# A change to a kernel

A Trainium2 kernel in raw Bass. Each change is traced through the code before it is run; then its result is given, and at the end why.

## The inputs

From the reference program:

~~~python
kernel_name = 'mk_gnn_ffn_d1_gnn_r8_6ff0ff'
~~~

The reference program's inputs, by name, type and shape:

~~~text
x: float32 [6250, 512]
src: int32 [100000]
dst: int32 [100000]
edge_attr_8: float32 [100000, 8]
L0_gnn_W: float32 [512, 512]
L0_gnn_b: float32 [512]
L0_gnn_w_att_src: float32 [8, 64]
L0_gnn_w_att_dst: float32 [8, 64]
L0_ffn_Wa: float32 [3, 160, 160]
L0_ffn_ba: float32 [3, 160]
L0_ffn_Ws: float32 [3, 160, 160]
L0_ffn_bs: float32 [3, 160]
~~~

## The kernel

This version passes the check below. Parts that the changes do not touch are left out, as marked.

~~~python
from contextlib import ExitStack
import concourse.bass as bass
import numpy as np
from concourse import mybir
F32 = mybir.dt.float32
I32 = mybir.dt.int32
BF16 = mybir.dt.bfloat16
ALU = mybir.AluOpType
ACT = mybir.ActivationFunctionType
AX = mybir.AxisListType.X
P = 128
N, D, HEADS, E = 6250, 512, 8, 100000
# ... lines 13 to 15 left out
NODE_TILES = -(-N // P)
NODES = NODE_TILES * P
ROWS = NODES + P
NOWHERE = NODES
DC = D // P
ROW = D + HEADS
GROUP = 6
GROUPS = -(-E // (P * GROUP))
EDGE_TILES = GROUPS * GROUP
TINY = 1e-30
FAR = 1 << 20
LOWEST = -3e38
SAFE_WIDTH = 64.0
RMAX = bass.bass_isa.ReduceOp.max
GE = 160
REM = GE - P
# ... lines 32 to 38 stand in the diff
CHUNKS = NODE_TILES // CHUNK
def turns(eng, total):
    for n in range(4):
        yield n, n % 2
    with eng.Fori(2, total // 2) as i:
        yield 2 * i, 0
        yield 2 * i + 1, 1
    if total % 2:
        yield total - 1, 0
def reused(turn, slots=2):
    return not (isinstance(turn, int) and turn < slots)
def dma_count(turn, slot, slots=2):
    if isinstance(turn, int):
        return 16 * ((turn - slot) // slots + 1)
    return (turn - slot) * (16 // slots) + 16
def wait_alone(eng, semaphore, value, went_on):
    eng.wait_ge(semaphore, value)
    eng.sem_inc(went_on, 1)
def edge_turns(eng):
    yield 0
    with eng.Fori(1, EDGE_TILES) as n:
        yield n
def split3(eng_wait, d, whole, hi, mid, lo, rest):
    nc_vector, wait = eng_wait
    nc_vector.tensor_copy(hi, whole).then_inc(d["hi"], 1)
    wait(d["hi"], 1)
    nc_vector.tensor_tensor(rest, whole, hi, ALU.subtract).then_inc(d["rest"], 1)
    wait(d["rest"], 1)
    nc_vector.tensor_copy(mid, rest).then_inc(d["mid"], 1)
    wait(d["mid"], 1)
    nc_vector.tensor_tensor(rest, rest, mid, ALU.subtract).then_inc(d["rest"], 1)
    wait(d["rest"], 2)
    nc_vector.tensor_copy(lo, rest).then_inc(d["lo"], 1)
def project(nc, top, banks, t, keep):
    with ExitStack() as ctx:
        def sb(name, shape, dt=F32):
            return ctx.enter_context(nc.sbuf_tensor(name, shape, dt))
        def sem(name):
            return top.enter_context(nc.semaphore(name))
# ... lines 78 to 86 left out
        zeros = sb("zeros", [P, ROW])
# ... lines 88 to 91 left out
        mean_var = sb("mean_var", [P, 2, 2])
        var_eps = sb("var_eps", [P, 2, 1])
        std = sb("std", [P, 2, 1])
        rstd = sb("rstd", [P, 2, 1])
# ... lines 96 to 104 left out
        s_dve_on = sem("dve_went_on")
# ... lines 106 to 114 left out
        parts = {k: sem("bias_" + k) for k in ("hi", "rest", "mid", "lo")}
        CONSTS = 6 * 16
        last = NODE_TILES - 1
        with nc.Block() as block:
            @block.sync
            def _(sp):
                def store(n, s):
                    sp.wait_ge(s_esrc, n + 1)
                    sp.dma_start(t["h"][bass.ds(n * P, P), :], hrow[:, s, :]).then_inc(s_out[s], 16)
                def load(n, s):
                    if reused(n):
                        sp.wait_ge(s_xn, n - 1)
                    sp.dma_start(xt[:, s, :], t["x"][bass.ds(n * P, P), :]).then_inc(s_x[s], 16)
                load(0, 0)
                load(1, 1)
                sp.dma_start(keep["ident"][:, :], t["ident"]).then_inc(s_const, 16)
# ... lines 131 to 136 left out
                for table in (t["h"], t["agg"]):
                    sp.dma_start(table[NODES:ROWS, :], zeros[:, :]).then_inc(s_ztab, 16)
                for n, s in turns(sp, NODE_TILES):
# ... lines 140 to 143 left out
                    sp.dma_start(t["agg"][bass.ds(n * P, P), :], zeros[:, :]).then_inc(s_ztab, 16)
# ... lines 145 to 149 left out
                sp.wait_ge(s_ztab, 16 * (NODE_TILES + 2))
            @block.gpsimd
            def _(pool):
                nc.gpsimd.memset(zeros[:, :], 0.0).then_inc(s_zero, 1)
# ... lines 154 to 162 left out
            def _(dve):
                def normalise(n, s):
                    dve.wait_ge(s_x[s], dma_count(n, s))
                    nc.vector.bn_stats(stats[:, s, :], xt[:, s, :]).then_inc(s_stats, 1)
                    wait_alone(dve, s_stats, n + 1, s_dve_on)
                    nc.vector.bn_aggr(mean_var[:, s, :], stats[:, s, :]).then_inc(s_mv, 1)
# ... lines 169 to 171 left out
                    nc.vector.tensor_scalar_add(var_eps[:, s, :], mean_var[:, s, 1:2], EPS).then_inc(s_ve, 1)
                    dve.wait_ge(s_std, n + 1)
                    nc.vector.reciprocal(rstd[:, s, :], std[:, s, :]).then_inc(s_rstd, 1)
# ... lines 175 to 177 left out
                    nc.vector.tensor_scalar(xn[:, s, :], xt[:, s, :], mean_var[:, s, 0:1], rstd[:, s, :],
                                            ALU.subtract, ALU.mult).then_inc(s_xn, 1)
                def scores(n, s):
# ... lines 181 to 192 left out
                    nc.vector.tensor_reduce(hrow[:, s, D:ROW], prod_src[:, :].rearrange("p (h d) -> p h d", h=HEADS),
                                            AX, ALU.add).then_inc(s_esrc, 1)
                    dve.wait_ge(s_pdst, n + 1)
                    nc.vector.tensor_reduce(keep["edst"][:, bass.ds(n * HEADS, HEADS)],
                                            prod_dst[:, s, :].rearrange("p (h d) -> p h d", h=HEADS), AX,
                                            ALU.add).then_inc(s_edst, 1)
                dve.wait_ge(s_const, CONSTS)
                split3((nc.vector, dve.wait_ge), parts, bias3[:, :], bias_part[0][:, :], bias_part[1][:, :],
                       bias_part[2][:, :], bias_rest[:, :])
                dve.wait_ge(parts["lo"], 1)
                nc.vector.tensor_scalar(bias_sum[0][:, :], bias_part[0][:, :], pick3[:, 0:1], None, ALU.mult
                                        ).then_inc(s_bias, 1)
                for i in (1, 2):
                    dve.wait_ge(s_bias, i)
                    nc.vector.scalar_tensor_tensor(bias_sum[i][:, :], bias_part[i][:, :], pick3[:, i:i + 1],
                                                   bias_sum[i - 1][:, :], ALU.mult, ALU.add).then_inc(s_bias, 1)
# ... lines 209 to 215 left out
            def _(pe):
                def gemm(n, s):
# ... lines 218 to 221 left out
                    for c in range(DC):
                        mm = nc.tensor.matmul(ps_h[s][:, :], xnT[:, s, c * P:(c + 1) * P], wt[:, c, :],
                                              start=False, stop=(c == DC - 1))
                    mm.then_inc(s_h, 1)
                def transpose(n, s):
                    pe.wait_ge(s_xn, n + 1)
                    if reused(n):
                        pe.wait_ge(s_xnT, n - 1)
                    for c in range(DC):
                        tr = nc.tensor.transpose(ps_t[s][:, c * P:(c + 1) * P], xn[:, s, c * P:(c + 1) * P],
                                                 keep["ident"][:, :])
                    tr.then_inc(s_tr, 1)
# ... lines 234 to 242 left out
            def _(act):
# ... lines 244 to 248 left out
                def sqrt(n, s):
                    act.wait_ge(s_ve, n + 1)
                    if reused(n):
                        act.wait_ge(s_rstd, n - 1)
                    nc.scalar.activation(std[:, s, :], var_eps[:, s, :], ACT.Sqrt).then_inc(s_std, 1)
# ... lines 254 to 272 left out
def attend_any(nc, top, banks, t, keep):
    with ExitStack() as ctx:
        def sb(name, shape, dt=F32):
            return ctx.enter_context(nc.sbuf_tensor(name, shape, dt))
        def sem(name):
            return ctx.enter_context(nc.semaphore(name))
        before = sb("before", [P, P])
# ... lines 280 to 308 left out
        sums, weights = banks[3], banks[4]
# ... lines 310 to 430 left out
                    nc.tensor.transpose(wide_t[:, 0:P], dst_wide[:, :], keep["ident"][:, :]
                                        ).then_inc(done["dstT"], 1)
# ... lines 433 to 442 left out
def finish(nc, top, banks, t, keep):
    with ExitStack() as ctx:
        def sb(name, shape, dt=F32):
            return ctx.enter_context(nc.sbuf_tensor(name, shape, dt))
        def sem(name):
            return top.enter_context(nc.semaphore(name))
        C = CHUNK
        w1 = sb("w1", [FEATS, 5, P])
        w2 = sb("w2", [P, 13, P])
        w3 = sb("w3", [P, 5, 8])
        b2 = sb("b2", [P, 5])
        b3 = sb("b3", [P, 8])
        countdown = sb("countdown", [P, 64])
        digits = sb("digits", [P, 16])
        x = sb("fx", [P, 2, C, D])
        agg = sb("fagg", [P, 2, C, ROW])
        y = sb("fy", [P, C, D])
        res = sb("fres", [P, 2, C, D])
        wsum = sb("fwsum", [P, C, HEADS])
        rsum = sb("frsum", [P, C, HEADS])
# ... lines 463 to 465 left out
        std = sb("fstd", [P, C])
        rstd = sb("frstd", [P, C])
        hits = sb("fhits", [P, C, 64])
        best = sb("fbest", [P, C, 4])
        first = sb("ffirst", [P, C, 4])
        feats = sb("ffeats", [P, C, FEATS])
        flags = sb("fflags", [P, C, 3])
        marked = sb("fmarked", [P, C, 4])
        featsT = sb("ffeatsT", [FEATS, C * P])
        h1 = sb("fh1", [P, 5, C * P])
        h2 = sb("fh2", [P, 5, C * P])
# ... lines 477 to 488 left out
        s_w = sem("mlp_weights_loaded")
        s_in = [sem("fin_loaded0"), sem("fin_loaded1")]
# ... lines 491 to 495 left out
        def chunks(eng):
            yield 0, 0, C
            yield 1, 1, C
            with eng.Fori(1, CHUNKS // 2) as i:
                yield 2 * i, 0, C
                yield 2 * i + 1, 1, C
            yield CHUNKS, 0, NODE_TILES - CHUNKS * C
        def vec_relu(k):
            return k % 2 == 1
        with nc.Block() as block:
            @block.sync
            def _(sp):
                for name, tile in (("w1", w1), ("w2", w2), ("w3", w3), ("b2", b2), ("b3", b3),
                                   ("countdown", countdown), ("digits", digits)):
                    dst = tile[:, :, :] if len(tile.shape) == 3 else tile[:, :]
                    sp.dma_start(dst, t[name]).then_inc(s_w, 16)
                for c, s, k in chunks(sp):
                    if reused(c):
                        sp.wait_ge(d["x1"], c - 1)
                    rows = bass.ds(c * (C * P), k * P)
# ... lines 516 to 556 left out
            def _(pe):
                pe.wait_ge(s_w, 7 * 16)
                for c, s, k in chunks(pe):
# ... lines 560 to 574 left out
                    for g in range(4):
                        bank = rot[(5 + g) % 6]
# ... lines 577 to 579 left out
                    bank = rot[9 % 6]
# ... lines 581 to 600 left out
                    def need(name, per=1):
                        dve.wait_ge(d[name], per * (c + 1))
# ... lines 603 to 608 left out
                    done("wsum", nc.vector.tensor_scalar_max(wsum[:, 0:k, :], ak[:, :, D:ROW], TINY))
# ... lines 610 to 618 left out
                    done("x1", nc.vector.tensor_tensor(xk, xk, ak[:, :, 0:D], ALU.add))
# ... lines 620 to 643 left out
                    done("best", nc.vector.tensor_reduce(
                        best[:, 0:k, :], hits[:, 0:k, :].rearrange("p k (f j) -> p k f j", j=16), AX, ALU.max))
                    need("best")
                    done("first", nc.vector.tensor_scalar(first[:, 0:k, :], best[:, 0:k, :], -1.0, 16.0,
                                                          ALU.mult, ALU.add))
# ... lines 649 to 670 left out
                        nc.vector.tensor_scalar_max(h1[:, g, 0:w], rot[g][:, 0:w], 0.0).then_inc(d["h1"], 1)
# ... lines 672 to 721 left out
def prepare(nc, top, banks, t, keep):
    with ExitStack() as ctx:
        def sb(name, shape, dt=F32):
            return ctx.enter_context(nc.sbuf_tensor(name, shape, dt))
        def sem(name):
            return top.enter_context(nc.semaphore(name))
# ... lines 728 to 730 left out
        spread = sb("spread", [P, 2 * GROUPS + 2 * HEADS])
# ... lines 732 to 750 left out
        parts = {k: sem("shifts_" + k) for k in ("hi", "rest", "mid", "lo")}
# ... lines 752 to 834 left out
def attend_windows(nc, top, banks, t, keep):
    with ExitStack() as ctx:
        def sb(name, shape, dt=F32):
            return ctx.enter_context(nc.sbuf_tensor(name, shape, dt))
        def sem(name):
            return top.enter_context(nc.semaphore(name))
        S3 = 3
        ident16 = sb("ident16", [P, P], BF16)
# ... lines 843 to 861 left out
        weights = banks[3]
# ... lines 863 to 866 left out
        s_i16 = sem("ident16_set")
# ... lines 868 to 890 left out
        with nc.Block() as block:
            @block.sync
            def _(sp):
                sp.dma_start(node_no[:, :], t["node_no"]).then_inc(s_no, 16)
                for g, s in rounds(sp, 0):
# ... lines 896 to 898 left out
                    sp.dma_start(window[:, s, :], t["shifts"][bass.ds(base, P), :]).then_inc(s_win[s], 48)
            @block.gpsimd
            def _(pool):
# ... lines 902 to 910 left out
                def put(g, s):
# ... lines 912 to 917 left out
                    pool.indirect_dma_start(
                        out=t["agg"][:, :], out_offset=bass.IndirectOffsetOnAxis(ap=put_idx[:, s, :], axis=0),
                        in_=summed[:, s, :], in_offset=None, bounds_check=ROWS - 1, oob_is_err=False,
                        compute_op=ALU.add).then_inc(s_put[s], 48)
# ... lines 922 to 927 left out
            def _(dve):
# ... lines 929 to 935 left out
                def scores(g, s):
                    dve.wait_ge(s_g[s], filled(g, s, 16 * GROUP))
                    dve.wait_ge(d["edge_dst"], g + 1)
                    nc.vector.tensor_reduce(
                        at_dst[:, :, :], edge_dst[:, 0:GROUP * 6 * HEADS]
                        .rearrange("p (j q c) -> p j c q", j=GROUP, q=3), AX, ALU.add).then_inc(d["at_dst"], 1)
                    dve.wait_ge(d["at_dst"], g + 1)
                    nc.vector.tensor_tensor(score[:, :, :], gathered[:, s, :, D:ROW], at_dst[:, :, 0:HEADS],
                                            ALU.add).then_inc(d["score"], 1)
# ... lines 945 to 952 left out
                def messages(g, s):
# ... lines 954 to 961 left out
                    nc.vector.tensor_tensor(
                        msg[:, s, :, :].rearrange("p j (h d) -> p j h d", h=HEADS),
                        gathered[:, s, :, 0:D].rearrange("p j (h d) -> p j h d", h=HEADS),
                        coef[:, :, :].unsqueeze(3).to_broadcast(shape), ALU.mult).then_inc(d["msg"], 1)
# ... lines 966 to 989 left out
            def _(pe):
                def at_edges(g, s):
# ... lines 992 to 995 left out
                    for j in range(GROUP):
                        at = j * 6 * HEADS
# ... lines 998 to 1000 left out
                def transpose(g, s):
                    pe.wait_ge(d["member16"], g + 1)
                    if not (isinstance(g, int) and g == 0):
                        pe.wait_ge(d["memberT"], g)
                    for j in range(GROUP):
                        last = nc.tensor.transpose(member_t[:, j * P:(j + 1) * P], member16[:, s, j, :],
                                                   ident16[:, :])
                    last.then_inc(d["member_t"], 1)
                def add_up(g, s, part):
# ... lines 1010 to 1015 left out
                    for j in range(part * half, (part + 1) * half):
                        first, final = j == 0, j == GROUP - 1
# ... lines 1018 to 1028 left out
                pe.wait_ge(s_i16, 1)
# ... lines 1030 to 1035 left out
            def _(act):
# ... lines 1037 to 1064 left out
                def evacuate(g, s):
# ... lines 1066 to 1069 left out
                    copy(put_idx[:, s, :], keep["put"][:, bass.ds(g, 1)]).then_inc(s_pidx, 1)
                copy(ident16[:, :], keep["ident"][:, :]).then_inc(s_i16, 1)
# ... lines 1072 to 1074 left out
                    stage(u, slot, 1, exps)
                    stage(u, slot, 0, widen_member)
                    stage(u, slot, 1, exps_middle)
                    stage(u, slot, 0, turn_member)
                    stage(u, slot, 3, evacuate)
def finish(nc, top, banks, t, keep):
    with ExitStack() as ctx:
        def sb(name, shape, dt=F32):
            return ctx.enter_context(nc.sbuf_tensor(name, shape, dt))
# ... lines 1084 to 1090 stand in the diff
        b3 = sb("b3", [P, 8])
        countdown = sb("countdown", [P, 64])
# ... lines 1093 to 1099 stand in the diff
        stats = sb("fstats", [P, C, 6])
        mean_var = sb("fmean_var", [P, C, 2])
        var_eps = sb("fvar_eps", [P, C])
        std = sb("fstd", [P, C])
        rstd = sb("frstd", [P, C])
# ... lines 1105 to 1117 stand in the diff
        added = sb("added", [P, C, 3])
        subbed = sb("subbed", [P, C, 3])
        value = sb("value", [P, C, 3])
        clipped = sb("clipped", [P, C, 3])
        shifted = sb("shifted", [P, C, 3])
# ... lines 1123 to 1158 stand in the diff
                    else:
# ... lines 1160 to 1174 stand in the diff
                sp.wait_ge(s_out[1], dma_count(CHUNKS - 1, 1))
            @block.gpsimd
            def _(pool):
                for c, s, k in chunks(pool):
# ... lines 1179 to 1242 stand in the diff
                    for j in range(k):
                        for g in range(5):
# ... lines 1245 to 1250 stand in the diff
                    def need(name):
                        dve.wait_ge(d[name], c + 1)
                    def need_tiles(name):
                        dve.wait_ge(d[name], c * C + k)
                    loaded = 2 * dma_count(c, s) if isinstance(c, int) else (c - s) * 16 + 32
                    dve.wait_ge(s_in[s], loaded)
                    xk, ak = x[:, s, 0:k, :], agg[:, s, 0:k, :]
                    nc.vector.tensor_scalar_max(wsum[:, 0:k, :], ak[:, :, D:ROW], TINY).then_inc(d["wsum"], 1)
                    need("wsum")
                    nc.vector.reciprocal(rsum[:, 0:k, :], wsum[:, 0:k, :]).then_inc(d["rsum"], 1)
                    need("rsum")
                    for j in range(k):
                        heads = agg[:, s, j, 0:D].rearrange("p (h d) -> p h d", h=HEADS)
                        nc.vector.tensor_tensor(heads, heads, rsum[:, j, :].unsqueeze(2)
                                                .to_broadcast([P, HEADS, HD]), ALU.mult).then_inc(d["scaled"], 1)
                    need_tiles("scaled")
                    nc.vector.tensor_tensor(xk, xk, ak[:, :, 0:D], ALU.add).then_inc(d["x1"], 1)
                    need("x1")
                    for j in range(k):
                        nc.vector.bn_stats(stats[:, j, :], x[:, s, j, :]).then_inc(d["stats"], 1)
                    wait_alone(dve, d["stats"], c * C + k, s_dve_on)
                    for j in range(k):
                        nc.vector.bn_aggr(mean_var[:, j, :], stats[:, j, :]).then_inc(d["mean_var"], 1)
                    need_tiles("mean_var")
                    nc.vector.tensor_scalar_add(var_eps[:, 0:k], mean_var[:, 0:k, 1], EPS).then_inc(d["var_eps"], 1)
# ... lines 1276 to 1295 stand in the diff
                                            AX, ALU.max).then_inc(d["best"], 1)
                    need("best")
# ... lines 1298 to 1305 stand in the diff
                    nc.vector.tensor_tensor(both[:, s, 0:k, 0], mark, sub, ALU.mult).then_inc(d["both"], 1)
                    need("both")
                    nc.vector.tensor_tensor(both[:, s, 0:k, 1], both[:, s, 0:k, 0], add, ALU.mult
                                            ).then_inc(d["all"], 1)
                    need("all")
                    nc.vector.tensor_tensor(picks[:, s, 0:k, 1], both[:, s, 0:k, 0], both[:, s, 0:k, 1],
                                            ALU.subtract).then_inc(d["m_sub"], 1)
                    need("m_sub")
                    need("m_add")
                    nc.vector.tensor_tensor(active[:, s, 0:k], picks[:, s, 0:k, 0], picks[:, s, 0:k, 1], ALU.add
# ... lines 1316 to 1318 left out
                def tail(c, s, k):
                    def need(name):
                        dve.wait_ge(d[name], c + 1)
                    need("y3")
                    nc.vector.tensor_tensor(v3[:, 0:k, :], y3[:, 0:8 * k].rearrange("p (k o) -> p k o", o=8),
                                            b3[:, :].unsqueeze(1).to_broadcast([P, k, 8]), ALU.add
                                            ).then_inc(d["v3"], 1)
                    need("v3")
                    nc.vector.tensor_tensor(added[:, 0:k, :], v3[:, 0:k, 0:3],
                                            picks[:, s, 0:k, 0:1].to_broadcast([P, k, 3]), ALU.mult
                                            ).then_inc(d["added"], 1)
                    nc.vector.tensor_tensor(subbed[:, 0:k, :], v3[:, 0:k, 3:6],
                                            picks[:, s, 0:k, 1:2].to_broadcast([P, k, 3]), ALU.mult
                                            ).then_inc(d["subbed"], 1)
                    need("added")
                    need("subbed")
                    nc.vector.tensor_tensor(value[:, 0:k, :], added[:, 0:k, :], subbed[:, 0:k, :], ALU.add
                                            ).then_inc(d["value"], 1)
                    need("value")
                    nc.vector.tensor_scalar(clipped[:, 0:k, :], value[:, 0:k, :], 0.0, 15.0, ALU.max, ALU.min
                                            ).then_inc(d["clipped"], 1)
                    need("clipped")
                    nc.vector.tensor_scalar_add(shifted[:, 0:k, :], clipped[:, 0:k, :], ROUNDER
                                                ).then_inc(d["shifted"], 1)
                    need("shifted")
                    nc.vector.tensor_scalar_add(rounded[:, 0:k, :], shifted[:, 0:k, :], -ROUNDER
                                                ).then_inc(d["rounded"], 1)
                    need("rounded")
                    need("res")
                    for j in range(k):
                        nc.vector.tensor_tensor(hot[:, j, :, :], digits[:, :, :],
                                                rounded[:, j, 0:2].unsqueeze(2).to_broadcast([P, 2, 16]),
                                                ALU.is_equal).then_inc(d["hot"], 1)
                    nc.vector.scalar_tensor_tensor(carry[:, 0:k], rounded[:, 0:k, 2], 0.5, active[:, s, 0:k],
                                                   ALU.is_gt, ALU.mult).then_inc(d["carry"], 1)
                    dve.wait_ge(d["hot"], c * C + k)
                    for j in range(k):
                        place = res[:, s, j, 128:160]
                        nc.vector.scalar_tensor_tensor(place, hot[:, j, :, :].rearrange("p a b -> p (a b)"),
                                                       active2[:, s, j:j + 1], place, ALU.mult, ALU.add
                                                       ).then_inc(d["placed"], 1)
# ... lines 1360 to 1379 stand in the diff
    with ExitStack() as top:
        def sb(name, shape, dt=F32):
            return top.enter_context(nc.sbuf_tensor("k_" + name, shape, dt))
        keep = {
            "src": sb("src", [P, GROUPS, GROUP], I32),
            "dst": sb("dst", [P, GROUPS, GROUP], I32),
            "dist": sb("dist", [P, EDGE_TILES, HEADS]),
            "rel": sb("rel", [P, EDGE_TILES]),
# ... lines 1388 to 1392 left out
            "ident": top.enter_context(nc.sbuf_tensor("ident", [P, P], F32)),
            "esrc": top.enter_context(nc.sbuf_tensor("esrc", [P, NODE_TILES * HEADS], F32)),
            "edst": top.enter_context(nc.sbuf_tensor("edst", [P, NODE_TILES * HEADS], F32)),
        }
        banks = [top.enter_context(nc.psum_tensor(f"bank{i}", [P, 512], F32)) for i in range(8)]
        t["h"] = nc.dram_tensor("table_h", (ROWS, ROW), F32).ap()
        t["agg"] = nc.dram_tensor("table_agg", (ROWS, ROW), F32).ap()
# ... lines 1400 to 1404 left out
        with nc.If(general):
            attend_any(nc, top, banks, t, keep)
        with nc.Else():
            attend_windows(nc, top, banks, t, keep)
        finish(nc, top, banks, t, keep)
def layout(x, src, dst, edge_attr_8, L0_gnn_W, L0_gnn_b, L0_gnn_w_att_src, L0_gnn_w_att_dst,
           L0_ffn_Wa, L0_ffn_ba, L0_ffn_Ws, L0_ffn_bs):
    a = {}
    a["x"] = np.zeros((NODES, D), np.float32)
    a["x"][:N] = x
    a["wt"] = L0_gnn_W.T
    a["bias3"] = np.broadcast_to(L0_gnn_b, (3, D))
    a["pick3"] = np.eye(3, dtype=np.float32)
    a["w_src"] = np.broadcast_to(L0_gnn_w_att_src.reshape(1, D), (P, D))
    a["w_dst"] = np.broadcast_to(L0_gnn_w_att_dst.reshape(1, D), (P, D))
    a["ident"] = np.eye(P, dtype=np.float32)
    a["before"] = np.tril(np.ones((P, P), np.float32), -1)
    for name, ends in (("src", src), ("dst", dst)):
        padded = np.full(EDGE_TILES * P, NOWHERE, np.int32)
        padded[:E] = ends
        a[name] = padded.reshape(GROUPS, GROUP, P).transpose(2, 0, 1)
    a["row_no"] = np.arange(P, dtype=np.float32)[:, None]
    a["node_no"] = np.broadcast_to(np.arange(P, dtype=np.float32), (P, P))
# ... lines 1428 to 1434 stand in the diff
    b3 = np.zeros((P, 8), np.float32)
    nets = [(L0_ffn_Wa, L0_ffn_ba), (L0_ffn_Ws, L0_ffn_bs)]
# ... lines 1437 to 1448 stand in the diff
        w2[last, 12, last] = w[1][P:, P:].T
        b2[:, g] = b[1][:P]
        b2[last, 4] = b[1][P:]
        outs = [(3 * net + pos, RESULT)] + [(3 * net + 2, CARRY_OUT)] * pos
        for out, row in outs:
# ... lines 1454 to 1460 stand in the diff
def kernel(**inputs):
    import concourse.bacc as bacc
    from concourse.bass_utils import run_bass_kernel_spmd
    arrays = {"in_" + k: np.ascontiguousarray(v) for k, v in layout(**{k: np.asarray(v) for k, v in inputs.items()}
                                                                     ).items()}
    nc = bacc.Bacc("TRN2", target_bir_lowering=False, num_devices=1)
    t = {}
    for name, shape in SHAPES.items():
# ... lines 1469 to 1474 left out
~~~

## The check

Each version is built for the chip and then run in the instruction-level simulator with its race detector on. The run must end, and the outputs must be finite and agree with the reference within bounds. A version can fail by a data race, a semaphore race, a deadlock, NaN or inf, wrong values, a read of memory that it has not written, or a refusal by the build. The simulator fills memory that was never written with NaN and refuses most reads of bytes that still belong to an earlier tile.

## Change 1, to the kernel above

~~~diff
--- before.py
+++ after.py
@@ -32,7 +32,8 @@
 RESULT, CARRY_OUT = 100, 101
 NIB_A, NIB_B, OP_ADD_IN, OP_SUB_IN = 0, 1, 35, 36
 X_OP_ADD, X_OP_SUB = 105, 106
-FEATS = 8
+OPS_AT = 16
+PAIRS = OPS_AT + 18
 COMBOS = [(0, 0), (0, 1), (1, 0), (1, 1)]
 OUTS = 6
 CHUNK = 4
@@ -1084,7 +1085,11 @@
         def sem(name):
             return top.enter_context(nc.semaphore(name))
         C = CHUNK
-        w1 = sb("w1", [FEATS, 5, P])
+        w1 = sb("w1", [PAIRS, 5, P])
+        w1_part = [sb(f"w1_part{i}", [PAIRS, 5, P], BF16) for i in range(3)]
+        w1_rest = sb("w1_rest", [PAIRS, 5, P])
+        w1_sum = [sb(f"w1_sum{i}", [PAIRS, 5, P], BF16) for i in range(3)]
+        w1_pick = sb("w1_pick", [PAIRS, 3])
         w2 = sb("w2", [P, 13, P])
         w3 = sb("w3", [P, 5, 8])
         b2 = sb("b2", [P, 5])
@@ -1093,7 +1098,7 @@
         digits = sb("digits", [P, 2, 16])
         x = sb("x_in", [P, 2, C, D])
         agg = sb("agg_in", [P, 2, C, ROW])
-        y = sb("y", [P, C, D])
+        y = sb("y", [P, 2, C, D])
         res = sb("res", [P, 2, C, D])
         wsum = sb("wsum", [P, C, HEADS])
         rsum = sb("rsum", [P, C, HEADS])
@@ -1105,13 +1110,15 @@
         hits = sb("hits", [P, C, 64])
         best = sb("best", [P, C, 4])
         first = sb("first", [P, C, 4])
-        feats = sb("feats", [P, 2, C, FEATS])
+        feats = sb("feats", [P, 2, C, PAIRS], BF16)
+        ops_rest = sb("ops_rest", [P, C, 2])
+        ident16 = sb("fident16", [P, P], BF16)
         flags = sb("flags", [P, C, 3])
         both = sb("both", [P, 2, C, 2])
         picks = sb("picks", [P, 2, C, 2])
         active = sb("active", [P, 2, C])
         active2 = sb("active2", [P, 2, C])
-        featsT = sb("featsT", [FEATS, C * P])
+        featsT = sb("featsT", [PAIRS, C * P], BF16)
         h1 = sb("h1", [P, 5, C * P])
         h2 = sb("h2", [P, 5, C * P])
         v3 = sb("v3", [P, C, 8])
@@ -1123,36 +1130,50 @@
         rounded = sb("rounded", [P, C, 3])
         hot = sb("hot", [P, C, 2, 16])
         carry = sb("carry", [P, C])
-        feats_t = banks[0]
+        feats_t = banks[0][:, :].bitcast(BF16)
         layer = banks[1:7]
         y3 = banks[7]
-        s_dve_on = sem("fin_dve_went_on")
+        s_dve_on, s_sp_on, s_pe_on = sem("fin_dve_went_on"), sem("fin_sp_went_on"), sem("fin_pe_went_on")
         s_w = sem("mlp_weights_loaded")
         s_ones = sem("feats_ones_set")
         s_in = [sem("chunk_loaded0"), sem("chunk_loaded1")]
         s_out = [sem("out_stored0"), sem("out_stored1")]
-        per_chunk = ("wsum rsum x1 var_eps std rstd res best first feats_ops feats_nibbles flags both m_add all "
+        parts = {k: sem("w1_" + k) for k in ("hi", "rest", "mid", "lo")}
+        s_w1, s_i16 = sem("w1_split"), sem("fin_ident16_set")
+        per_chunk = ("wsum rsum x1 var_eps std rstd res best first ops_hi ops_rest ops_mid ops_rest2 ops_lo "
+                     "feats_nibbles flags both m_add all "
                      "m_sub active active2 feats_t featsT mm h1 h2 y3 v3 added subbed value clipped shifted "
                      "rounded carry carried").split()
         per_tile = "scaled stats mean_var y hits hot placed".split()
         d = {k: sem("fin_" + k) for k in per_chunk + per_tile}
         def chunks(eng):
-            yield 0, 0, C
-            yield 1, 1, C
-            with eng.Fori(1, CHUNKS // 2) as i:
+            for c in range(4):
+                yield c, c % 2, C
+            with eng.Fori(2, CHUNKS // 2) as i:
                 yield 2 * i, 0, C
                 yield 2 * i + 1, 1, C
             yield CHUNKS, 0, NODE_TILES - CHUNKS * C
+        LAST = NODE_TILES - CHUNKS * C
+        def is_last(c):
+            return isinstance(c, int) and c == CHUNKS
         with nc.Block() as block:
             @block.sync
             def _(sp):
-                for name, tile in (("w1", w1), ("w2", w2), ("w3", w3), ("b2", b2), ("b3", b3),
+                for name, tile in (("w1", w1), ("w1_pick", w1_pick), ("w2", w2), ("w3", w3), ("b2", b2), ("b3", b3),
                                    ("countdown", countdown), ("digits", digits)):
                     whole = tile[:, :, :] if len(tile.shape) == 3 else tile[:, :]
                     sp.dma_start(whole, t[name]).then_inc(s_w, 16)
+                def load(c, s, k):
+                    if reused(c):
+                        wait_alone(sp, d["res"], c - 1, s_sp_on)
+                    rows = bass.ds(c * (C * P), k * P)
+                    sp.dma_start(x[:, s, 0:k, :], t["x"][rows, :].rearrange("(k p) n -> p k n", p=P)
+                                 ).then_inc(s_in[s], 16)
+                    sp.dma_start(agg[:, s, 0:k, :], t["agg"][rows, :].rearrange("(k p) n -> p k n", p=P)
+                                 ).then_inc(s_in[s], 16)
                 def store(c, s, k):
-                    sp.wait_ge(d["placed"], c * C + k)
-                    sp.wait_ge(d["carried"], c + 1)
+                    wait_alone(sp, d["placed"], c * C + k, s_sp_on)
+                    wait_alone(sp, d["carried"], c + 1, s_sp_on)
                     if k == C:
                         sp.dma_start(t["out"][bass.ds(c * (C * P), C * P), :].rearrange("(k p) n -> p k n", p=P),
                                      res[:, s, :, :]).then_inc(s_out[s], 16)
@@ -1160,15 +1181,10 @@
                         rows = N - CHUNKS * C * P
                         sp.dma_start(t["out"][N - rows:N, :], res[0:rows, s, 0, :]).then_inc(s_out[s], 16)
                 for c, s, k in chunks(sp):
-                    if reused(c):
-                        sp.wait_ge(d["res"], c - 1)
-                    rows = bass.ds(c * (C * P), k * P)
-                    sp.dma_start(x[:, s, 0:k, :], t["x"][rows, :].rearrange("(k p) n -> p k n", p=P)
-                                 ).then_inc(s_in[s], 16)
-                    sp.dma_start(agg[:, s, 0:k, :], t["agg"][rows, :].rearrange("(k p) n -> p k n", p=P)
-                                 ).then_inc(s_in[s], 16)
-                    if reused(c):
-                        store(c - 2, s, C)
+                    load(c, s, k)
+                    if reused(c, 3):
+                        store(c - 3, 1 - s, C)
+                store(CHUNKS - 2, 0, C)
                 store(CHUNKS - 1, 1, C)
                 store(CHUNKS, 0, NODE_TILES - CHUNKS * C)
                 sp.wait_ge(s_out[0], dma_count(CHUNKS, 0))
@@ -1179,64 +1195,80 @@
                     pool.wait_ge(d["y"], c * C + k)
                     if reused(c):
                         pool.wait_ge(s_out[s], dma_count(c - 2, s))
-                    nc.gpsimd.tensor_tensor(res[:, s, 0:k, :], x[:, s, 0:k, :], y[:, 0:k, :], ALU.add
+                    nc.gpsimd.tensor_tensor(res[:, s, 0:k, :], x[:, s, 0:k, :], y[:, s, 0:k, :], ALU.add
                                             ).then_inc(d["res"], 1)
             @block.scalar
             def _(act):
-                def relus(c, k):
+                def sqrt(c, k):
+                    act.wait_ge(d["var_eps"], c + 1)
+                    nc.scalar.activation(std[:, 0:k], var_eps[:, 0:k], ACT.Sqrt).then_inc(d["std"], 1)
+                def features(c, k):
                     w = k * P
                     act.wait_ge(d["feats_t"], c + 1)
                     if reused(c, 1):
-                        act.wait_ge(d["mm"], 10 * c)
-                    nc.scalar.activation(featsT[:, 0:w], feats_t[0:FEATS, 0:w], ACT.Copy).then_inc(d["featsT"], 1)
+                        act.wait_ge(d["mm"], 10 * (c - 1) + 5)
+                    nc.scalar.activation(featsT[:, 0:w], feats_t[0:PAIRS, 0:w], ACT.Copy).then_inc(d["featsT"], 1)
+                def relu1(c, k):
+                    w = k * P
                     for g in range(5):
                         act.wait_ge(d["mm"], 10 * c + g + 1)
                         nc.scalar.activation(h1[:, g, 0:w], layer[g][:, 0:w], ACT.Relu).then_inc(d["h1"], 1)
-                    for g in range(5):
+                def relu2(c, k, groups):
+                    w = k * P
+                    for g in groups:
                         act.wait_ge(d["mm"], 10 * c + 5 + g + 1)
                         if reused(c, 1):
                             act.wait_ge(d["y3"], c)
                         nc.scalar.activation(h2[:, g, 0:w], layer[(5 + g) % 6][:, 0:w], ACT.Relu,
                                              bias=b2[:, g:g + 1]).then_inc(d["h2"], 1)
-                act.wait_ge(s_w, 7 * 16)
+                act.wait_ge(s_w, 8 * 16)
+                nc.scalar.activation(ident16[:, :], keep["ident"][:, :], ACT.Copy).then_inc(s_i16, 1)
+                sqrt(0, C)
+                features(0, C)
                 for c, s, k in chunks(act):
-                    act.wait_ge(d["var_eps"], c + 1)
-                    nc.scalar.activation(std[:, 0:k], var_eps[:, 0:k], ACT.Sqrt).then_inc(d["std"], 1)
-                    if isinstance(c, int) and c == 0:
-                        continue
-                    relus(c - 1, C)
-                relus(CHUNKS, NODE_TILES - CHUNKS * C)
+                    relu1(c, k)
+                    if not is_last(c):
+                        if isinstance(c, int) and c == CHUNKS - 1:
+                            sqrt(c + 1, LAST)
+                        else:
+                            sqrt(c + 1, C)
+                    relu2(c, k, (0, 1, 2))
+                    if not is_last(c):
+                        features(c + 1, LAST if isinstance(c, int) and c == CHUNKS - 1 else C)
+                    relu2(c, k, (3, 4))
             @block.tensor
             def _(pe):
-                pe.wait_ge(s_w, 7 * 16)
-                for c, s, k in chunks(pe):
-                    w = k * P
-                    pe.wait_ge(s_ones, 2)
-                    pe.wait_ge(d["feats_ops"], c + 1)
-                    pe.wait_ge(d["feats_nibbles"], c + 1)
+                def transpose(c, s, k):
+                    for name in ("ops_hi", "ops_mid", "ops_lo"):
+                        pe.wait_ge(d[name], c + 1)
                     if reused(c, 1):
                         pe.wait_ge(d["featsT"], c)
-                    for j in range(k):
-                        last = nc.tensor.transpose(feats_t[0:FEATS, j * P:(j + 1) * P], feats[:, s, j, :],
-                                                   keep["ident"][:, :])
+                    wait_alone(pe, d["feats_nibbles"], c + 1, s_pe_on)
+                    for j in range(k):
+                        last = nc.tensor.transpose(feats_t[0:PAIRS, j * P:(j + 1) * P], feats[:, s, j, :],
+                                                   ident16[:, :])
                     last.then_inc(d["feats_t"], 1)
+                def layer1(c, k):
+                    w = k * P
                     pe.wait_ge(d["featsT"], c + 1)
-                    if reused(c, 1):
-                        pe.wait_ge(d["h2"], 5 * c)
                     for g in range(5):
-                        nc.tensor.matmul(layer[g][:, 0:w], w1[:, g, :], featsT[:, 0:w], start=True,
+                        if reused(c, 1):
+                            pe.wait_ge(d["h2"], 5 * (c - 1) + min(g + 2, 5))
+                        nc.tensor.matmul(layer[g][:, 0:w], w1_sum[2][:, g, :], featsT[:, 0:w], start=True,
                                          stop=True).then_inc(d["mm"], 1)
-                    pe.wait_ge(d["h1"], 5 * (c + 1))
-                    for g in range(4):
+                def layer2(c, k, groups):
+                    w = k * P
+                    for g in groups:
                         bank = layer[(5 + g) % 6]
-                        nc.tensor.matmul(bank[:, 0:w], w2[:, g, :], h1[:, g, 0:w], start=True, stop=False)
-                        nc.tensor.matmul(bank[:, 0:w], w2[:, 4 + g, :], h1[:, 4, 0:w], start=False,
-                                         stop=True).then_inc(d["mm"], 1)
-                    bank = layer[9 % 6]
-                    for g in range(5):
-                        last = nc.tensor.matmul(bank[:, 0:w], w2[:, 8 + g, :], h1[:, g, 0:w], start=(g == 0),
-                                                stop=(g == 4))
-                    last.then_inc(d["mm"], 1)
+                        if g < 4:
+                            pairs = ((g, g), (4 + g, 4))
+                        else:
+                            pairs = tuple((8 + i, i) for i in range(5))
+                        for i, (weights, units) in enumerate(pairs):
+                            last = nc.tensor.matmul(bank[:, 0:w], w2[:, weights, :], h1[:, units, 0:w],
+                                                    start=(i == 0), stop=(i == len(pairs) - 1))
+                        last.then_inc(d["mm"], 1)
+                def layer3(c, k):
                     pe.wait_ge(d["h2"], 5 * (c + 1))
                     if reused(c, 1):
                         pe.wait_ge(d["v3"], c)
@@ -1245,6 +1277,21 @@
                             last = nc.tensor.matmul(y3[:, 8 * j:8 * j + 8], h2[:, g, j * P:(j + 1) * P],
                                                     w3[:, g, :], start=(g == 0), stop=(g == 4))
                     last.then_inc(d["y3"], 1)
+                pe.wait_ge(s_w, 8 * 16)
+                pe.wait_ge(s_ones, 2)
+                pe.wait_ge(s_i16, 1)
+                pe.wait_ge(s_w1, 3)
+                transpose(0, 0, C)
+                for c, s, k in chunks(pe):
+                    layer1(c, k)
+                    if reused(c, 1):
+                        layer3(c - 1, C)
+                    pe.wait_ge(d["h1"], 5 * (c + 1))
+                    layer2(c, k, (0, 1, 2))
+                    if not is_last(c):
+                        transpose(c + 1, 1 - s, LAST if isinstance(c, int) and c == CHUNKS - 1 else C)
+                    layer2(c, k, (3, 4))
+                layer3(CHUNKS, LAST)
             @block.vector
             def _(dve):
                 def front(c, s, k):
@@ -1276,20 +1323,34 @@
                     need("std")
                     nc.vector.reciprocal(rstd[:, 0:k], std[:, 0:k]).then_inc(d["rstd"], 1)
                     need("rstd")
-                    if reused(c, 1):
-                        dve.wait_ge(d["res"], c)
-                    for j in range(k):
-                        nc.vector.tensor_scalar(y[:, j, :], x[:, s, j, :], mean_var[:, j, 0:1], rstd[:, j:j + 1],
+                    if reused(c):
+                        dve.wait_ge(d["res"], c - 1)
+                    for j in range(k):
+                        nc.vector.tensor_scalar(y[:, s, j, :], x[:, s, j, :], mean_var[:, j, 0:1], rstd[:, j:j + 1],
                                                 ALU.subtract, ALU.mult).then_inc(d["y"], 1)
                     need_tiles("y")
                     if reused(c):
                         dve.wait_ge(d["feats_t"], c - 1)
-                    nc.vector.tensor_copy(feats[:, s, 0:k, 4:6], y[:, 0:k, X_OP_ADD:X_OP_SUB + 1]
-                                          ).then_inc(d["feats_ops"], 1)
-                    for j in range(k):
-                        nc.vector.scalar_tensor_tensor(hits[:, j, :], y[:, j, 16:80], 0.5, countdown[:, :],
+                    def ops(part):
+                        return feats[:, s, 0:k, OPS_AT:].rearrange("p k (i w o) -> p k i w o", i=3, w=3)[:, :, part]
+                    def spread(in_):
+                        return in_.unsqueeze(2).to_broadcast([P, k, 3, 2])
+                    codes = y[:, s, 0:k, X_OP_ADD:X_OP_SUB + 1]
+                    nc.vector.tensor_copy(ops(0), spread(codes)).then_inc(d["ops_hi"], 1)
+                    need("ops_hi")
+                    nc.vector.tensor_tensor(ops_rest[:, 0:k, :], codes, ops(0)[:, :, 0, :], ALU.subtract
+                                            ).then_inc(d["ops_rest"], 1)
+                    need("ops_rest")
+                    nc.vector.tensor_copy(ops(1), spread(ops_rest[:, 0:k, :])).then_inc(d["ops_mid"], 1)
+                    need("ops_mid")
+                    nc.vector.tensor_tensor(ops_rest[:, 0:k, :], ops_rest[:, 0:k, :], ops(1)[:, :, 0, :],
+                                            ALU.subtract).then_inc(d["ops_rest2"], 1)
+                    need("ops_rest2")
+                    nc.vector.tensor_copy(ops(2), spread(ops_rest[:, 0:k, :])).then_inc(d["ops_lo"], 1)
+                    for j in range(k):
+                        nc.vector.scalar_tensor_tensor(hits[:, j, :], y[:, s, j, 16:80], 0.5, countdown[:, :],
                                                        ALU.is_gt, ALU.mult).then_inc(d["hits"], 1)
-                    nc.vector.tensor_scalar(flags[:, 0:k, :], y[:, 0:k, 0:3], 0.5, None, ALU.is_gt
+                    nc.vector.tensor_scalar(flags[:, 0:k, :], y[:, s, 0:k, 0:3], 0.5, None, ALU.is_gt
                                             ).then_inc(d["flags"], 1)
                     need_tiles("hits")
                     nc.vector.tensor_reduce(best[:, 0:k, :], hits[:, 0:k, :].rearrange("p k (f j) -> p k f j", j=16),
@@ -1298,8 +1359,15 @@
                     nc.vector.tensor_scalar(first[:, 0:k, :], best[:, 0:k, :], -1.0, 16.0, ALU.mult, ALU.add
                                             ).then_inc(d["first"], 1)
                     need("first")
-                    nc.vector.scalar_tensor_tensor(feats[:, s, 0:k, 0:4], best[:, 0:k, :], 0.0, first[:, 0:k, :],
-                                                   ALU.is_gt, ALU.mult).then_inc(d["feats_nibbles"], 1)
+                    for j in range(k):
+                        ins = nc.vector.scalar_tensor_tensor(
+                            feats[:, s, j, 0:12].rearrange("p (w f) -> p w f", w=3),
+                            best[:, j, :].unsqueeze(1).to_broadcast([P, 3, 4]), 0.0,
+                            first[:, j, :].unsqueeze(1).to_broadcast([P, 3, 4]), ALU.is_gt, ALU.mult)
+                    ins.then_inc(d["feats_nibbles"], 1)
+                def choose(c, s, k):
+                    def need(name):
+                        dve.wait_ge(d[name], c + 1)
                     need("flags")
                     mark, add, sub = (flags[:, 0:k, i] for i in range(3))
                     nc.vector.tensor_tensor(picks[:, s, 0:k, 0], mark, add, ALU.mult).then_inc(d["m_add"], 1)
@@ -1360,20 +1428,34 @@
                     need("carry")
                     nc.vector.tensor_tensor(res[:, s, 0:k, 160], res[:, s, 0:k, 160], carry[:, 0:k], ALU.add
                                             ).then_inc(d["carried"], 1)
-                dve.wait_ge(s_w, 7 * 16)
-                nc.vector.memset(feats[:, :, :, 6:7], 1.0).then_inc(s_ones, 1)
-                nc.vector.memset(feats[:, :, :, 7:8], 0.0).then_inc(s_ones, 1)
+                dve.wait_ge(s_w, 8 * 16)
+                nc.vector.memset(feats[:, :, :, 12:15], 1.0).then_inc(s_ones, 1)
+                nc.vector.memset(feats[:, :, :, 15:16], 0.0).then_inc(s_ones, 1)
+                split3((nc.vector, dve.wait_ge), parts, w1[:, :, :], w1_part[0][:, :, :], w1_part[1][:, :, :],
+                       w1_part[2][:, :, :], w1_rest[:, :, :])
+                dve.wait_ge(parts["lo"], 1)
+                nc.vector.tensor_scalar(w1_sum[0][:, :, :], w1_part[0][:, :, :], w1_pick[:, 0:1], None, ALU.mult
+                                        ).then_inc(s_w1, 1)
+                for i in (1, 2):
+                    dve.wait_ge(s_w1, i)
+                    nc.vector.scalar_tensor_tensor(w1_sum[i][:, :, :], w1_part[i][:, :, :], w1_pick[:, i:i + 1],
+                                                   w1_sum[i - 1][:, :, :], ALU.mult, ALU.add).then_inc(s_w1, 1)
+                front(0, 0, C)
+                choose(0, 0, C)
                 for c, s, k in chunks(dve):
-                    front(c, s, k)
-                    if isinstance(c, int) and c == 0:
-                        continue
-                    tail(c - 1, 1 - s, C)
-                tail(CHUNKS, 0, NODE_TILES - CHUNKS * C)
+                    if not is_last(c):
+                        after = LAST if isinstance(c, int) and c == CHUNKS - 1 else C
+                        front(c + 1, 1 - s, after)
+                    if reused(c, 1):
+                        tail(c - 1, 1 - s, C)
+                    if not is_last(c):
+                        choose(c + 1, 1 - s, after)
+                tail(CHUNKS, 0, LAST)
 ROUNDER = 1.5 * 2.0 ** 23
 SHAPES = {
     "x": (NODES, D), "wt": (D, D), "bias3": (3, D), "pick3": (3, 3), "w_src": (P, D), "w_dst": (P, D), "ident": (P, P),
     "src": (P, GROUPS, GROUP), "dst": (P, GROUPS, GROUP), "row_no": (P, 1), "node_no": (P, P), "dist": (P, EDGE_TILES, HEADS), "before": (P, P),
-    "w1": (FEATS, 5, P), "w2": (P, 13, P), "w3": (P, 5, 8), "b2": (P, 5), "b3": (P, 8),
+    "w1": (PAIRS, 5, P), "w1_pick": (PAIRS, 3), "w2": (P, 13, P), "w3": (P, 5, 8), "b2": (P, 5), "b3": (P, 8),
     "countdown": (P, 64), "digits": (P, 2, 16),
 }
 def program(nc, t):
@@ -1428,7 +1510,8 @@
     dist = np.zeros((EDGE_TILES * P, HEADS), np.float32)
     dist[:E] = edge_attr_8
     a["dist"] = dist.reshape(EDGE_TILES, P, HEADS).transpose(1, 0, 2)
-    w1 = np.zeros((FEATS, 5, P), np.float32)
+    w1 = np.zeros((PAIRS, 5, P), np.float32)
+    w1_pick = np.zeros((PAIRS, 3), np.float32)
     w2 = np.zeros((P, 13, P), np.float32)
     w3 = np.zeros((P, 5, 8), np.float32)
     b2 = np.zeros((P, 5), np.float32)
@@ -1437,12 +1520,15 @@
     for g, (net, pos) in enumerate(COMBOS):
         w, b = nets[net]
         last = slice(REM * g, REM * (g + 1))
-        rows = [(pos, NIB_A), (2 + pos, NIB_B), (4, OP_ADD_IN), (5, OP_SUB_IN)]
-        for row, col in rows:
-            w1[row, g] = w[0][:P, col]
-            w1[row, 4, last] = w[0][P:, col]
-        w1[6, g] = b[0][:P]
-        w1[6, 4, last] = b[0][P:]
+        for part in range(3):
+            rows = [(4 * part + pos, w[0][:, NIB_A]), (4 * part + 2 + pos, w[0][:, NIB_B]), (12 + part, b[0])]
+            for i in range(3):
+                at = OPS_AT + 6 * i + 2 * part
+                rows += [(at, w[0][:, OP_ADD_IN]), (at + 1, w[0][:, OP_SUB_IN])]
+            for row, units in rows:
+                w1[row, g] = units[:P]
+                w1[row, 4, last] = units[P:]
+                w1_pick[row, part] = 1
         w2[:, g] = w[1][:P, :P].T
         w2[last, 4 + g] = w[1][:P, P:].T
         w2[:, 8 + g, last] = w[1][P:, :P].T
@@ -1454,7 +1540,7 @@
             w3[:, g, out] = w[2][row, :P]
             w3[last, 4, out] = w[2][row, P:]
             b3[:, out] = b[2][row]
-    a.update(w1=w1, w2=w2, w3=w3, b2=b2, b3=b3)
+    a.update(w1=w1, w1_pick=w1_pick, w2=w2, w3=w3, b2=b2, b3=b3)
     a["countdown"] = np.broadcast_to(np.tile(16.0 - np.arange(16), 4).astype(np.float32), (P, 64))
     a["digits"] = np.broadcast_to(np.arange(16).astype(np.float32), (P, 2, 16))
     return a
~~~

### Trace

1. The diff, hunk by hunk.
- Constants: `FEATS` goes; `OPS_AT = 16`, `PAIRS = 34`.
- Tiles: `w1` grows to 34 rows; `w1_part`, `w1_rest`, `w1_sum`, `w1_pick`, `ops_rest`, `ident16` are new; `y` gets two slots; `feats` and `featsT` become BF16.
- `feats_t` is bank 0 seen as BF16. New semaphores `ops_hi` to `ops_lo`, `parts`, `s_w1`, `s_i16`, `s_sp_on`, `s_pe_on`. `chunks` peels four trips, then `Fori(2, 6)`, then chunk 12.
- SP: `load` and `store` split, the store lags by three. Pool: `y[:, s]`.
- ACT: `sqrt`, `features`, `relu1`, `relu2`. PE: `transpose`, `layer1`, `layer2`, `layer3`, re-interleaved.
- DVE: `front`, `choose`, `tail`, the split of the operation codes and of `w1`.
- Host: `SHAPES`, `w1`, `w1_pick`.

2. Names and counts. `NODE_TILES` = 49, `CHUNKS` = 12, `LAST` = 1. `FEATS` survives only in the first `finish`, whose body never runs because the later definition replaces it. The load loop has eight tiles, which matches `8 * 16` on ACT, PE and DVE. `w1_pick` is 2-D and takes the `tile[:, :]` branch. Visible growth is about 19 KiB: 8192 bytes for `y`, 2560 for `w1_rest`, 7680 for the six BF16 copies. The visible tiles of `finish` come to roughly 110 KiB, and the printed `keep` tiles to about 35 KiB, so 208 KiB is not near on what is printed. The semaphore total depends on left-out lines; this hunk adds about a dozen.

3. Feature layout. Nibbles go to columns 0:12 as (w f), ones to 12:15, zero to 15, codes to 16:34 as (i w o). The host uses `4 * part + pos`, `12 + part` and `OPS_AT + 6 * i + 2 * part`, the same map. Each row but row 15, the zero one, picks one weight part, so `w1_sum[2]` holds hi, mid or lo of that row; adding a zero is exact in BF16. Nibble values are integers up to 16, exact. The codes are split three ways against three weight parts, so precision stays near fp32. All 34 columns are written before the first transpose: `s_ones` 2, the three ops waits and `feats_nibbles`.

4. Operand legality. The BF16 transpose writes a BF16 view with 128 even, unit-step columns per tile. The Trainium skill's PSUM page allows a transpose to write the input dtype, and such even aligned runs land in place. ACT may read BF16 from PSUM. The matmul has both operands BF16, 34 rows, 512 fp32 output columns: one bank. `ops(part)` has shape [P, k, 3, 2], equal to `spread(...)`. The nibble instruction is issued per tile with shape [P, 3, 4].

5. Does one increment on the last nibble instruction cover the earlier ones? Only `ins.then_inc` at j = 3 signals. The skill gives VectorE a strict FIFO, with the next op not started until the pipe empties. That page also warns that this is no fence for an unwaited same-engine read. Here the reader is PE, waiting on the completion semaphore of the last instruction, which cannot start before the earlier ones drained. The order holds, with some residual doubt about the detector.

6. Chunk 12. `isinstance(c, int) and c == CHUNKS - 1` would select `LAST` when c = 11. But 11 comes from `Fori(2, 6)` as `2 * i + 1`, never an int. So `front(12)`, `choose(12)`, `sqrt(12)`, `features(12)` and `transpose(12)` all run with k = 4, while `load(12)` brings one tile. Does this break something? The counts: `need_tiles` asks 48 + 4 = 52 and DVE supplies four increments; Pool asks `y` ≥ 49, met by tile 0. `hot` and `placed` are raised only in `tail(12, 0, 1)`, reaching 49, as SP asks.

7. Data of the extra tiles. x and agg slot 0, tiles 1 to 3, hold chunk 10: written bytes. Scaling agg again by 1/wsum leaves zeros at zero and otherwise should be finite. `load(12)` waits `res` ≥ 11, so Pool has finished chunk 10 before DVE rewrites these x tiles; `y` slot 0 is guarded by `res` ≥ 11 too. Pool reads tile 0 while DVE writes tiles 1 to 3: disjoint. Layers run at width 128 for c = 12, so the extra columns of `featsT` are ignored. The miscount is wasteful, not wrong.

8. Load counts. `front(4, 0)` is called with int 4: 2 * 16 * 3 = 96. For 5, slot 1: (5 - 1) * 16 + 32 = 96. For 12 as an expression: 12 * 16 + 32 = 224 = 7 loads of 32. Each next load of a slot waits for `res` of its previous use, so increments of two loads cannot mix.

9. SP order. c = 3 stores chunk 0 from slot 0; c = 12 stores 9 from slot 1; then 10, 11 and 12 follow. Pool at chunk c needs `s_out` of c - 2, issued on SP at trip c + 1 after `load(c + 1)`, which needs `res` ≥ c, that is chunk c - 1. This closes backwards. `placed` of c - 2 comes from the DVE trip c - 1, before `front(c + 1)`.

10. PSUM banks. Second-layer groups 0 to 4 use `layer` 5, 0, 1, 2, 3. `layer1(c)` waits `h2` ≥ 5(c-1) + 2, 3, 4, 5, 5 for banks 0 to 4: bank 0 after relu group 1, bank 3 after group 4. Bank 4 was last read by `relu1(c-1)`, older still. Group 0 into bank 5 follows `relu2(c-1)`. Banks 0 to 3 in the second layer follow `h1` ≥ 5(c+1). For `feats_t`, `transpose(c)` waits `featsT` ≥ c. For `y3`, `layer3(c)` waits `v3` ≥ c.

11. SBUF reuse. `features(c)` waits `mm` ≥ 10(c-1)+5, so `layer1(c-1)` has read `featsT`. `relu1(c)` waits `mm` ≥ 10c+1, after all reads of `h1` by chunk c-1. `relu2(c)` waits `y3` ≥ c. `choose(c+1)` reuses the slot that `tail(c-1)` reads, and comes after it. `flags` is rewritten by `front(c+1)` after `choose(c)`. `feats[s]` is guarded by `feats_t` ≥ c-1. `std` is read before `var_eps` of the next chunk is issued.

12. Cycle search at a middle trip, c = 5. DVE `front(6)` needs `sqrt(6)`, which follows `relu1(5)`, which needs `layer1(5)`. PE `transpose(6)` needs `front(6)` and sits after `layer2(5, 0..2)`; ACT `features(6)` sits after the matching relus. `layer3(4)` needs `v3` ≥ 4, from `tail(3)` in DVE trip 4, after `front(5)`, which is already satisfied. `relu2(5)` needs `y3` ≥ 5 from `layer3(4)`. No loop. At the end `tail(12)` needs `layer3(12)`, which needs `h2` 65 and `v3` ≥ 12 from `tail(11)`.

13. Start. ACT sets `ident16` after its `s_w` wait; PE waits `s_i16`, `s_ones` 2 and `s_w1` 3. `split3` waits between its dependent steps, and each `s_w1` stage waits for the previous one.

14. Weighing. The riskiest new access is the four-tile `front` of chunk 12 over stale tiles; `wait_alone(sp, d["res"], c - 1, s_sp_on)` and the `res` wait before `y` close it. Remaining doubt lies in the single nibble increment and unseen budgets. The forecast is a pass.

Verdict before the run: it passes the check (chance of passing: 77 in 100).

### Result

The version passed the check.

## Why change 1 passed

A near version deadlocked:

~~~text
DeadlockException: Deadlock detected!
simulate(): machine quiescent with 17 timeline(s) still parked — deadlock:
  core 0 I-3022: parked on SemWait { wait: SyncWait { sync_type: semaphore, id: 166, ant_name: Some("fin_placed"), wait_mode: sem_ge_reg, wait_value: None, wait_reg: Some("SP_tmp_3018") }, receive_overhead_ns: 0 }
  core 0 I-3172: parked on SemWait { wait: SyncWait { sync_type: semaphore, id: 241, ant_name: Some("fin_var_eps"), wait_mode: sem_ge_imm, wait_value: Some(3), wait_reg: None }, receive_overhead_ns: 8 }
[cut]
~~~

From that version to this one (the hunks that bear on the fault; 4 others are left out):

~~~diff
--- before.py
+++ after.py
@@ -1148,7 +1148,7 @@
         d = {k: sem("fin_" + k) for k in per_chunk + per_tile}
         def chunks(eng):
-            yield 0, 0, C
-            yield 1, 1, C
-            with eng.Fori(1, CHUNKS // 2) as i:
+            for c in range(4):
+                yield c, c % 2, C
+            with eng.Fori(2, CHUNKS // 2) as i:
                 yield 2 * i, 0, C
                 yield 2 * i + 1, 1, C
@@ -1182,7 +1182,8 @@
                         sp.dma_start(t["out"][N - rows:N, :], res[0:rows, s, 0, :]).then_inc(s_out[s], 16)
                 for c, s, k in chunks(sp):
-                    if reused(c):
-                        store(c - 2, s, C)
                     load(c, s, k)
+                    if reused(c, 3):
+                        store(c - 3, 1 - s, C)
+                store(CHUNKS - 2, 0, C)
                 store(CHUNKS - 1, 1, C)
                 store(CHUNKS, 0, NODE_TILES - CHUNKS * C)
~~~

The place where this could most easily have broken is the SP queue's order of loads and stores. DVE now runs `front(c + 1, 1 - s, after)` before `tail(c - 1, 1 - s, C)`, so the `placed` and `carried` counts of chunk 0 come in DVE trip 1, behind `front(2)`, which needs `load(2)`.

The near version put `store(c - 2, s, C)` ahead of `load(c, s, k)`. At c = 2, SP waited for chunk 0's `placed` before loading chunk 2. The message fits: one wait is on `fin_placed` with `sem_ge_reg` and `SP_tmp_3018`, as inside `Fori(1, ...)`. The other is on `fin_var_eps` at 3, which is `sqrt(2, C)` on ACT, starved because `front(2)` never got its data. That SP's wait closes a cycle with `front(2)` on DVE is read from the code; the message does not say it.

Here `load(c, s, k)` comes first and `store(c - 3, 1 - s, C)` follows. `tail(c - 3)` sits behind `front(c - 1)`, whose load is already issued. The four peeled trips keep `reused(c, 3)` from asking for chunk -1 at c = 2. Pool's `s_out` wait for chunk c - 2 is met by the store in SP trip c + 1, behind a load that needs only `res` of chunk c - 1. The deciding rule is in the code: each queue waits in program order.

On a chip. No chip run of this version is shown, and a pass in the simulator leaves that open.

The trace in hindsight. Step 9 decided it: it places the store of chunk c - 2 behind `load(c + 1)`, and its `placed` before `front(c + 1)`. Step 14 ranks the stale tiles of chunk 12 as riskiest, but the near run points to the SP order.

Step 2, "about 19 KiB": its terms sum to 18,432 bytes, and with `feats`, `featsT`, `ident16`, `ops_rest` and `w1_pick` the growth is 17,996. Also "about 35 KiB": the printed `keep` tiles take 38,232 bytes. Step 3, "integers up to 16": where `best` is above 0, `first` is 16 minus a best of 1 to 16, and elsewhere the feature is 0, so features reach 15. Step 5, "cannot start before the earlier ones drained", is too strong: the Trainium skill's VectorE page adds that a next op that is not held starts earlier, so the drain alone does not show that the last increment covers the earlier writes.

The pass settles the doubts on space, semaphores and the single nibble increment for this build and simulator only. The space and semaphore totals rested on left-out lines.

To carry over. When one engine's work is moved a chunk ahead, check on the queue that both loads and stores that no store's wait depends on a load placed after it. Check too that the peeled trips cover the new store lag.
